# A change to a kernel

A Trainium2 kernel in raw Bass. Each change is traced through the code before it is run; then its result is given, and at the end why.

## The inputs

The reference program's inputs, by name, type and shape:

~~~text
x: float32 [50000, 96]
src: int32 [25000]
dst: int32 [25000]
edge_attr_4: float32 [25000, 4]
edge_attr_96: float32 [25000, 96]
L0_gnn_W_edge: float32 [96, 96]
L0_gnn_b_edge: float32 [96]
L0_gnn_eps: float32 []
L0_gnn_W1: float32 [96, 96]
L0_gnn_b1: float32 [96]
L0_gnn_W2: float32 [96, 96]
L0_gnn_b2: float32 [96]
L1_gnn_W_node: float32 [96, 96]
L1_gnn_b_node: float32 [96]
L1_gnn_g_node: float32 [96]
L1_gnn_beta_node: float32 [96]
L1_gnn_W_edge: float32 [4, 96]
L1_gnn_b_edge: float32 [96]
L1_gnn_g_edge: float32 [96]
L1_gnn_beta_edge: float32 [96]
L1_gnn_W_msg: float32 [288, 96]
L1_gnn_b_msg: float32 [96]
L1_gnn_g_msg: float32 [96]
L1_gnn_beta_msg: float32 [96]
~~~

## The kernel

This version passes the check below. Parts that the changes do not touch are left out, as marked.

~~~python
from contextlib import ExitStack
import concourse.bass as bass
from concourse import mybir
FP32 = mybir.dt.float32
BF16 = mybir.dt.bfloat16
INT32 = mybir.dt.int32
ALU = mybir.AluOpType
ACT = mybir.ActivationFunctionType
AX = mybir.AxisListType
P = 128
NODES, EDGES, C, CE = 50000, 25000, 96, 4
LN_EPS = BN_EPS = 1e-5
G = 4
W = G * P
NT = -(-NODES // W) * G
NG = NT // G
ET = -(-EDGES // P)
EG = ET // G
TILES = NT + 1
DUMP = NT - 1
EDGES_LAST = EDGES - (ET - 1) * P
EW_LAST = EDGES - (EG - 1) * W
# ... lines 23 to 29 stand in the diff
def done(g):
    return g + 1 + START
def ago(g, n):
    return g + 1 + START - n
def landed(turn):
    return 16 * (turn + 1)
def pairs_landed(g, pair=0):
    return 16 * (g * 2 + pair)
class Step:
    def __init__(self, it, pos, unroll, count=None):
        self.it, self.pos, self.unroll, self.count = it, pos, unroll, count
    def group(self, lag):
        return self.it * self.unroll + (self.pos - lag)
    def slot(self, lag, depth=2):
        return (self.pos - lag) % depth
    def turn(self, lag, depth=2):
        return self.it * (self.unroll // depth) + (self.pos - lag) // depth
    def live(self, lag):
        return self.count is None or 0 <= self.group(lag) < self.count
    def last(self, lag):
        return self.count is not None and self.group(lag) == self.count - 1
    def again(self, lag, n=2):
        return self.count is None or self.group(lag) >= n
def run_steps(eng, count, lag, step, unroll):
    first, last = lag // unroll + 1, count // unroll
    for t in range(first * unroll):
        step(Step(t // unroll, t % unroll, unroll, count))
    with eng.Fori(first, last) as it:
        for pos in range(unroll):
            step(Step(it, pos, unroll))
    for t in range(last * unroll, count + lag):
        step(Step(t // unroll, t % unroll, unroll, count))
def settle_waits(eng, mark):
    eng.sem_inc(mark, 1)
class Phase:
# ... lines 65 to 72 left out
    def sb(self, name, shape, dt=FP32):
        return self.stack.enter_context(self.nc.sbuf_tensor(f"{self.name}_{name}", shape, dt))
    def ps(self, name, shape, dt=FP32):
        return self.stack.enter_context(self.nc.psum_tensor(f"{self.name}_ps_{name}", shape, dt))
    def sem(self, name):
        return self.stack.enter_context(self.nc.semaphore(f"{self.name}_{name}"))
    def sems(self, name, n=2):
        return [self.sem(f"{name}{i}") for i in range(n)]
    def count(self, name):
        s = self.sem(name)
        self.counts.append(s)
        return s
# ... lines 85 to 89 left out
def span(start, n):
    return slice(start, start + n) if isinstance(start, int) else bass.ds(start, n)
def tiles(g, n=G):
    return span(g * G, n)
def per_tile(a):
    return a.rearrange("p (t o) -> p t o", o=1).broadcast_to([P, a.shape[1], C])
def edge_phase_0(nc, d, k):
    with Phase(nc, "e0") as ph:
# ... lines 98 to 107 left out
        first = ph.sb("first_mask", [P, 2, 2 * P])
# ... lines 109 to 114 left out
        sd = ph.sb("std", [P, 2, 3 * G])
# ... lines 116 to 119 left out
        shift = ph.sb("shift", [P, 2, G])
# ... lines 121 to 136 left out
        rows_made, ones_made = ph.sem("rows_made"), ph.sem("ones_made")
# ... lines 138 to 141 left out
        std_made, rs_made, nb_made = ph.count("std_made"), ph.count("rs_made"), ph.count("nb_made")
# ... lines 143 to 147 left out
        pool_mark, dve_mark = ph.sem("pool_mark"), ph.sem("dve_mark")
        xrows = d["x"].rearrange("p t c -> (p t) c")
        aggrows = d["agg0"].rearrange("p t c -> (p t) c")
        LAG = 6
        def steps(eng, step):
            run_steps(eng, EG, LAG, step, 4)
        with nc.Block() as block:
# ... lines 155 to 165 left out
                def step(t):
                    if t.live(0):
                        g, s = t.group(0), t.slot(0)
                        sp.wait_ge(ef_made, ago(g, 2))
                        sp.dma_start(ea4T[:, s, :], d["ea4T"][:, span(g * W, W)]).then_inc(ea4_in[s], 16)
                        sp.wait_ge(bn_made, ago(g, 2))
                        sp.dma_start(k.R[:, span(g * 2 * G, 2 * G), :], d["x"][:, span(g * 2 * G, 2 * G), :]).then_inc(x_in[s], 16)
                    if t.live(2):
                        g, s = t.group(2), t.slot(2)
                        sp.wait_ge(pre_made, ago(g, 2))
                        sp.dma_start(eaT[0:C, s, :], d["eaT"][:, span(g * W, W)]).then_inc(ea_in[s], 16)
                        sp.wait_ge(earlier_made, ago(g, 2))
                        sp.dma_start(dr[:, s, :], d["dst_row"][:, span(g * W, W)].broadcast_to([P, W])).then_inc(dr_in[s], 16)
# ... lines 179 to 231 left out
                def step(t):
                    for half in range(2):
                        if t.live(6):
                            for j in (2 * half, 2 * half + 1):
                                scatter(t, j)
                        if t.live(0):
                            for j in (2 * half, 2 * half + 1):
                                gather(t, j)
# ... lines 240 to 243 left out
            def _(dve):
# ... lines 245 to 266 left out
                def step(t):
# ... lines 268 to 314 left out
                    if t.live(4):
                        g, s = t.group(4), t.slot(4)
                        for j in range(G):
                            n = (j % 2 + 1) * P
                            at = (j // 2) * 2 * P
                            last = V.scalar_tensor_tensor(junk[:, j, 0:n], dr[:, s, at:at + n], k.dst_f[:, span(g * G + j, 1)],
# ... lines 321 to 330 left out
            def _(act):
                A = nc.scalar
# ... lines 333 to 363 left out
            def _(pe):
                T = nc.tensor
# ... lines 366 to 368 left out
                def step(t):
# ... lines 370 to 378 left out
                    if t.live(2):
# ... lines 380 to 382 left out
                        T.matmul(ps_ef[s][:, :], k.w_ef[:, :], ea4T[:, s, :], start=True, stop=True).then_inc(ef_made, 1)
                    if t.live(5):
# ... lines 385 to 388 left out
                        for j in range(G):
                            for u in range(2):
                                i = j // 2 * 2 + u
                                last = T.matmul(ps_tot[s][:, j, :], S[:, s, i, (j % 2) * P:(j % 2 + 1) * P], msg[:, s, i, :],
                                                start=(u == 0), stop=(u == 1))
                        last.then_inc(tot_made, 1)
                steps(pe, step)
def node_phase(nc, d, k):
# ... lines 397 to 403 stand in the diff
        nm = ph.sb("less_mean", [P, 2, G])
        sd = ph.sb("std", [P, 2, G])
        rs = ph.sb("rstd", [P, 2, G])
        h1 = ph.sb("h1", [P, 4, G, C])
# ... lines 408 to 411 left out
        fold = ph.sb("ef_fold", [C, C1])
        ps_T = [ph.ps(f"T{s}", [C1, W]) for s in range(2)]
        ps_1 = [ph.ps(f"w1{s}", [C, W]) for s in range(2)]
        ps_2 = [ph.ps(f"w2{s}", [P, G, C]) for s in range(2)]
# ... lines 416 to 422 stand in the diff
        w2_made, x1_made, bn_made, mv_made = (ph.count(n) for n in ("w2_made", "x1_made", "bn_made", "mv_made"))
        nm_made, std_made, relu_made, rs_made = (ph.count(n) for n in ("nm_made", "std_made", "relu_made", "rs_made"))
        h1_made = [ph.sem(f"h1_made{s}") for s in range(2)]
        pool_mark, dve_mark, act_mark = ph.sem("pool_mark"), ph.sem("dve_mark"), ph.sem("act_mark")
        LAG = 11
        def steps(eng, step):
            run_steps(eng, NG, LAG, step, 4)
        with nc.Block() as block:
            @block.sync
            def _(sp):
                sp.wait_ge(zero_made, 1)
                sp.dma_start(d["agg1"][:, NT:TILES, :], zero[:, 0:TILES - NT, :]).then_inc(agg1_zeroed, 16)
                sp.dma_start(d["h1"][:, NT:TILES, :], zero[:, 0:TILES - NT, :]).then_inc(agg1_zeroed, 16)
                def step(t):
                    if t.live(11):
                        g, s = t.group(11), t.slot(11, 4)
                        sp.wait_ge(h1_made[t.slot(11)], t.turn(11) + 1)
                        sp.dma_start(d["h1"][:, tiles(g), :], h1[:, s, :, :]).then_inc(h1_out[s], 16)
                    if t.live(0):
                        g, s = t.group(0), t.slot(0, 4)
                        sp.wait_ge(T_made, ago(g, 4))
                        sp.dma_start(agg[:, s, :, :], d["agg0"][:, tiles(g), :]).then_inc(agg_in[s], 16)
                        if t.pos % 2 == 0:
                            sp.dma_start(d["agg1"][:, tiles(g, 2 * G), :], zero[:, :, :]).then_inc(agg1_zeroed, 16)
# ... lines 447 to 463 stand in the diff
                    if t.live(2):
                        g, s = t.group(2), t.slot(2, 4)
                        pool.wait_ge(h0_made, done(g))
                        pool.wait_ge(agg_in[s], landed(t.turn(2, 4)))
                        pool.tensor_tensor(agg[:, s, :, 0:C], h0[:, t.slot(2), :, :], agg[:, s, :, 0:C], ALU.add).then_inc(hh_made, 1)
                    if t.live(0):
                        g, s = t.group(0), t.slot(0)
                        pool.wait_ge(hh_made, ago(g, 2))
                        pool.tensor_tensor(h0[:, s, :, :], k.R[:, tiles(g), :], per_tile(k.mean[:, tiles(g)]), ALU.subtract).then_inc(less_made, 1)
                    if t.live(10) and not t.slot(10):
# ... lines 474 to 476 left out
                        pool.tensor_tensor(h1[:, t.slot(10, 4), :, :], h1[:, t.slot(10, 4), :, :], per_tile(rs[:, s, :]), ALU.mult).then_inc(h1_made[s], 1)
                steps(pool, step)
            @block.scalar
            def _(act):
# ... lines 481 to 487 stand in the diff
                        act.wait_ge(nm_made, done(g))
                        act.wait_ge(rs_made, ago(g, 2))
                        A.activation(sd[:, s, :], mv[:, s, :, 1], ACT.Sqrt, bias=k.ln_eps[:, :]).then_inc(std_made, 1)
                        act.wait_ge(h1_out[t.slot(9, 4)], landed(t.turn(9, 4)))
                        for j in range(G):
                            last = A.activation(h1[:, t.slot(9, 4), j, :], k.R[:, span(g * G + j, 1), :], ACT.Relu, bias=nm[:, s, j:j + 1])
                        last.then_inc(relu_made, 1)
                    if t.live(4):
# ... lines 496 to 503 stand in the diff
                        act.wait_ge(w2_made, ago(g, 2))
                        A.activation(r1T[0:C, s, :], ps_1[s][:, :], ACT.Relu, bias=k.b1[:, :]).then_inc(r1_made, 1)
                steps(act, step)
            @block.vector
# ... lines 508 to 514 stand in the diff
                dve.wait_ge(setup, 2)
                V.tensor_tensor(efa[:, :], efa[:, :], k.bn_gb[:, 2:3], ALU.mult).then_inc(setup, 1)
                dve.wait_ge(setup, 3)
                V.tensor_scalar(fold[:, 0:C], k.ident[0:C, 0:C], efa[:, :], None, ALU.mult)
                V.tensor_tensor(fold[:, C:C1], efmv[:, 0:1], efa[:, :], ALU.mult).then_inc(setup, 1)
                dve.wait_ge(setup, 4)
                V.tensor_tensor(fold[:, C:C1], k.bn_gb[:, 3:4], fold[:, C:C1], ALU.subtract).then_inc(setup, 1)
                dve.wait_ge(fold_made, 1)
                V.tensor_copy(k.w_ef_msg[0:C, :], ps_f[0:C, :])
                V.tensor_tensor(k.w_ef_msg[C:C1, :], ps_f[C:C1, :], k.b_msg[C:C1, :], ALU.add)
                def step(t):
                    if t.live(8):
                        g, s = t.group(8), t.slot(8)
                        dve.wait_ge(w2_made, done(g))
                        V.tensor_tensor(k.R[:, tiles(g), :], ps_2[s][:, :, :], k.R[:, tiles(g), :], ALU.add).then_inc(x1_made, 1)
# ... lines 530 to 554 left out
                    if t.live(10) and t.slot(10):
# ... lines 556 to 558 left out
                        V.tensor_tensor(h1[:, t.slot(10, 4), :, :], h1[:, t.slot(10, 4), :, :], per_tile(rs[:, s, :]), ALU.mult).then_inc(h1_made[s], 1)
                    if t.live(8):
                        g, s = t.group(8), t.slot(8)
                        dve.wait_ge(mv_made, done(g))
                        V.tensor_scalar(nm[:, s, :], mv[:, s, :, 0], -1.0, None, ALU.mult).then_inc(nm_made, 1)
                steps(dve, step)
            @block.tensor
            def _(pe):
# ... lines 567 to 573 stand in the diff
                        pe.wait_ge(r1_made, done(g))
                        pe.wait_ge(x1_made, ago(g, 2))
                        for j in range(G):
                            last = T.matmul(ps_2[s][:, j, :], r1T[:, s, j * P:(j + 1) * P], k.w2[:, :], start=True, stop=True)
                        last.then_inc(w2_made, 1)
                    if t.live(3):
                        g, s = t.group(3), t.slot(3)
                        pe.wait_ge(hh_made, done(g))
                        pe.wait_ge(hhT_made, ago(g, 2))
# ... lines 583 to 585 left out
                    if t.live(5):
# ... lines 587 to 589 left out
                        T.matmul(ps_1[s][:, :], k.w1[:, :], hhT[0:C, s, :], start=True, stop=True).then_inc(w1_made, 1)
                steps(pe, step)
def edge_phase_1(nc, d, k):
    with Phase(nc, "e1") as ph:
        hs = ph.sb("h_src", [P, 4, G, C])
        hd = ph.sb("h_dst", [P, 4, G, C])
        ea4T = ph.sb("ea4T", [CE, 2, W])
        dr = ph.sb("dst_row", [P, 2, W], INT32)
        hsT = ph.sb("h_srcT", [C, W])
        hdT = ph.sb("h_dstT", [C, W])
        efT = ph.sb("efT", [C1, W])
        msg = ph.sb("msg", [P, 2, G, C1])
        S = ph.sb("same_dst", [P, 2, G, 2 * P])
# ... lines 603 to 657 stand in the diff
                pool.memset(msg[:, :, :, C:C1], 1.0).then_inc(ones_made, 1)
                pool.memset(nothing[:, :], 0.0).then_inc(nothing_made, 1)
                for v in range(2):
                    pool.sem_inc(uT_out[v], 16)
                def gather(t, j):
                    g, s = t.group(0), t.slot(0, 4)
                    if j == 0:
# ... lines 665 to 667 left out
                        settle_waits(pool, pool_mark)
# ... lines 669 to 683 left out
                def step(t):
                    for half in range(2):
                        if t.live(0):
                            for j in (2 * half, 2 * half + 1):
                                gather(t, j)
                        if t.live(4):
                            for j in (2 * half, 2 * half + 1):
                                scatter(t, j)
                steps(pool, step)
                for u in range(2):
                    pool.wait_ge(scattered[u], pairs_landed(EG))
            @block.vector
            def _(dve):
                V = nc.vector
                V.memset(efT[C:C1, :], 1.0).then_inc(ones_made, 1)
                def indices(t):
                    g, s = t.group(0), t.slot(0, 4)
                    if t.again(0, 4):
                        dve.wait_ge(hs_in[s], 16 * G * t.turn(0, 4))
                        dve.wait_ge(hd_in[s], 16 * G * t.turn(0, 4))
# ... lines 704 to 723 stand in the diff
                        for j in range(G):
# ... lines 725 to 730 stand in the diff
                            for u in range(2):
# ... lines 732 to 749 stand in the diff
                        act.wait_ge(m_made, done(g))
                        act.wait_ge(tot_made, ago(g, 2))
                        A.activation(msg[:, s, :, 0:C], ps_m[:, :, :], ACT.Relu).then_inc(msg_made, 1)
                    if t.live(2):
                        g = t.group(2)
                        act.wait_ge(s_made, done(g))
                        act.wait_ge(m_made, ago(g, 1))
# ... lines 757 to 762 stand in the diff
                        if t.again(3):
# ... lines 764 to 776 stand in the diff
                T = nc.tensor
                pe.wait_ge(nothing_made, 1)
                pe.wait_ge(ones_made, 2)
                T.matmul(ps_gram[:, :], nothing[:, 0:C], nothing[:, :], start=True, stop=False)
                def transposes(to, of, s, made):
                    for j in range(G):
# ... lines 783 to 797 stand in the diff
                        pe.wait_ge(sT_out, done(g))
# ... lines 799 to 801 left out
                        for j in range(G):
# ... lines 803 to 808 stand in the diff
                        pe.wait_ge(sT_out, ago(g, 1))
                        transposes(ps_s, hs, s, s_made)
                        pe.wait_ge(hd_in[s], 16 * G * (t.turn(2, 4) + 1))
                        pe.wait_ge(dT_out, ago(g, 1))
                        transposes(ps_d, hd, s, d_made)
# ... lines 814 to 821 stand in the diff
                        for j in range(G):
                            r = EDGES_LAST if j == G - 1 and t.last(3) else P
# ... lines 824 to 829 stand in the diff
                            for u in range(2):
                                i = j // 2 * 2 + u
# ... lines 832 to 861 stand in the diff
        LAG = 5
        def steps(eng, step):
            run_steps(eng, NG, LAG, step, 4)
# ... lines 865 to 877 stand in the diff
                ph.prime(pool)
                for out in y_out:
                    pool.sem_inc(out, 16)
                def step(t):
                    if t.live(4):
                        g, s = t.group(4), t.slot(4, 4)
                        pool.wait_ge(sum_made, done(g))
                        pool.wait_ge(scaled, done(g))
                        pool.tensor_tensor(y[:, s, :, :], y[:, s, :, :], agg[:, s, :, :], ALU.add).then_inc(y_made, 1)
                steps(pool, step)
            @block.vector
            def _(dve):
                V = nc.vector
                n = 0
                def settle(ins):
                    nonlocal n
# ... lines 894 to 917 stand in the diff
                    if t.live(3):
                        g, s = t.group(3), t.slot(3, 4)
                        dve.wait_ge(ps_made, done(g))
                        dve.wait_ge(y_out[s], landed(t.turn(3, 4)))
                        V.tensor_tensor(y[:, s, :, :], ps_y[t.slot(3)][:, :, :], k.R[:, tiles(g), :], ALU.add).then_inc(sum_made, 1)
                    if t.live(2):
                        g, s = t.group(2), t.slot(2, 4)
                        dve.wait_ge(agg_in[s], landed(t.turn(2, 4)))
                        V.tensor_tensor(agg[:, s, :, :], agg[:, s, :, :], a_rows, ALU.mult).then_inc(scaled, 1)
                steps(dve, step)
            @block.scalar
# ... lines 929 to 935 stand in the diff
                        act.wait_ge(y_made, done(g))
                        act.dma_start(d["out"][:, tiles(g), :], y[:, s, :, :]).then_inc(y_out[s], 16)
                steps(act, step)
                for s in range(4):
                    act.wait_ge(y_out[s], landed(-(-(NG - s) // 4)))
            @block.tensor
            def _(pe):
# ... lines 943 to 957 stand in the diff
    with Phase(nc, "all") as ph:
        k = Kept()
        k.R = ph.sb("x", [P, NT, C])
        k.rstd = ph.sb("rstd", [P, NT])
        k.mean = ph.sb("mean", [P, NT])
# ... lines 963 to 966 left out
        k.ident = ph.sb("ident", [P, P])
        k.ln_eps = ph.sb("ln_eps", [P, 1])
# ... lines 969 to 975 left out
        k.w_node = ph.sb("w_node", [C, C])
        k.b_node = ph.sb("b_node", [C, 1])
# ... lines 978 to 980 left out
        k.bn_gb = ph.sb("bn_gb", [C, 6])
        k.ef_bn = ph.sb("ef_bn", [C, EG, 6])
        k.u_bn = ph.sb("u_bn", [C, NG, 6])
        k.gram = ph.sb("gram", [C, C1])
# ... lines 985 to 988 left out
def kernel(x, src, dst, edge_attr_4, edge_attr_96, L0_gnn_W_edge, L0_gnn_b_edge, L0_gnn_eps, L0_gnn_W1, L0_gnn_b1,
# ... lines 990 to 1010 left out
    arrays = {
# ... lines 1012 to 1021 left out
        "bn_gb": np.concatenate([column(a) for a in (L1_gnn_g_node, L1_gnn_beta_node, L1_gnn_g_edge, L1_gnn_beta_edge,
# ... lines 1023 to 1026 left out
    d = {n: nc.dram_tensor(f"in_{n}", a.shape, mybir.dt.from_np(a.dtype), kind="ExternalInput").ap()
         for n, a in arrays.items()}
# ... lines 1029 to 1035 stand in the diff
    return np.asarray(got).transpose(1, 0, 2).reshape(NT * P, C)[:NODES]
~~~

## The check

Each version is built for the chip and then run in the instruction-level simulator with its race detector on. The run must end, and the outputs must be finite and agree with the reference within bounds. A version can fail by a data race, a semaphore race, a deadlock, NaN or inf, wrong values, a read of memory that it has not written, or a refusal by the build. The simulator fills memory that was never written with NaN and refuses most reads of bytes that still belong to an earlier tile. The race detector takes semaphore waits and drains, with what follows from them, as order. Queue order serves between TensorE's matmuls and transposes, except in the row-tile case below; on another engine it does not order a compute instruction's write after an earlier compute instruction's read, whatever the distance. It also counts as data races, when nothing orders them, two engines on one PSUM bank and 32-partition quadrant, reads included; two matmuls from different row tiles of one tiling mode into one bank and quadrant; and two Pool instructions in which different Q7 cores both read or both write the same 16 partitions, the cores being counted from each operand's start partition. A wait on an engine's compute instruction covers its earlier compute instructions. Most reads of SBUF or PSUM bytes last written under another tensor's name are refused, padding included.

## Change 1, to the kernel above

~~~diff
--- before.py
+++ after.py
@@ -23,7 +23,6 @@
 NW_LAST = NODES - (NG - 1) * W
 assert ET % G == 0 and G == 4 and DUMP * P >= NODES and NG == 2 * EG
 C1 = C + 1
-DEGREE, ONES, UROWS = C, C + 1, C + 2
 ZN = 72
 ZW = TILES * C1 // ZN
 START = 4
@@ -397,7 +396,7 @@
     with Phase(nc, "n0") as ph:
         h0 = ph.sb("h0", [P, 2, G, C])
         agg = ph.sb("agg", [P, 4, G, C1])
-        hhT = ph.sb("hhT", [UROWS, 2, W])
+        hhT = ph.sb("hhT", [C1, 2, W])
         r1T = ph.sb("r1T", [C1, 2, W])
         bn = ph.sb("bn", [P, 2, G, 6])
         mv = ph.sb("mean_var", [P, 2, G, 2])
@@ -416,7 +415,7 @@
         ps_f = ph.ps("fold", [C1, C])
         setup = ph.sem("setup")
         std_ef, fold_made, zero_made, ones_made = (ph.sem(n) for n in ("std_ef", "fold_made", "zero_made", "ones_made"))
-        agg_in, h1_out, rows_out = ph.sems("agg_in", 4), ph.sems("h1_out", 4), ph.sems("rows_out")
+        agg_in, h1_out, deg_out = ph.sems("agg_in", 4), ph.sems("h1_out", 4), ph.sems("deg_out")
         agg1_zeroed = ph.sem("agg1_zeroed")
         less_made, h0_made, hh_made = ph.count("less_made"), ph.count("h0_made"), ph.count("hh_made")
         T_made, hhT_made, w1_made, r1_made = (ph.count(n) for n in ("T_made", "hhT_made", "w1_made", "r1_made"))
@@ -447,17 +446,17 @@
                     if t.live(5):
                         g, s = t.group(5), t.slot(5)
                         sp.wait_ge(hhT_made, done(g))
-                        sp.dma_start(d["uT"][DEGREE:UROWS, span(g * W, W)], hhT[DEGREE:UROWS, s, :]).then_inc(rows_out[s], 16)
+                        sp.dma_start(d["deg"][:, span(g * W, W)], hhT[C:C1, s, :]).then_inc(deg_out[s], 16)
                 steps(sp, step)
                 sp.wait_ge(agg1_zeroed, 16 * (NG // 2 + 2))
                 for s in range(4):
                     sp.wait_ge(h1_out[s], landed(-(-(NG - s) // 4)))
                 for s in range(2):
-                    sp.wait_ge(rows_out[s], landed(NG // 2))
+                    sp.wait_ge(deg_out[s], landed(NG // 2))
             @block.gpsimd
             def _(pool):
                 ph.prime(pool)
-                for out in h1_out + rows_out:
+                for out in h1_out + deg_out:
                     pool.sem_inc(out, 16)
                 pool.memset(zero[:, :, :], 0.0).then_inc(zero_made, 1)
                 def step(t):
@@ -481,7 +480,7 @@
                 A = nc.scalar
                 act.wait_ge(setup, 1)
                 A.activation(efsd[:, :], efmv[:, 1:2], ACT.Sqrt, bias=k.ln_eps[0:C, :]).then_inc(std_ef, 1)
-                act.wait_ge(ones_made, 2)
+                act.wait_ge(ones_made, 1)
                 def step(t):
                     if t.live(9):
                         g, s = t.group(9), t.slot(9)
@@ -496,8 +495,8 @@
                         g, s = t.group(4), t.slot(4)
                         act.wait_ge(T_made, done(g))
                         act.wait_ge(w1_made, ago(g, 2))
-                        act.wait_ge(rows_out[s], landed(t.turn(4)))
-                        A.copy(hhT[0:C1, s, :], ps_T[s][:, :]).then_inc(hhT_made, 1)
+                        act.wait_ge(deg_out[s], landed(t.turn(4)))
+                        A.copy(hhT[:, s, :], ps_T[s][:, :]).then_inc(hhT_made, 1)
                     if t.live(6):
                         g, s = t.group(6), t.slot(6)
                         act.wait_ge(w1_made, done(g))
@@ -508,7 +507,6 @@
             def _(dve):
                 V = nc.vector
                 V.memset(r1T[C:C1, :, :], 1.0).then_inc(ones_made, 1)
-                V.memset(hhT[C:UROWS, :, :], 1.0).then_inc(ones_made, 1)
                 V.bn_aggr(efmv[:, :], k.ef_bn[:, :, :]).then_inc(setup, 1)
                 dve.wait_ge(std_ef, 1)
                 V.reciprocal(efa[:, :], efsd[:, :]).then_inc(setup, 1)
@@ -567,7 +565,7 @@
                 T = nc.tensor
                 pe.wait_ge(setup, 5)
                 T.matmul(ps_f[:, :], fold[:, :], k.w_msg[:, 2, :], start=True, stop=True).then_inc(fold_made, 1)
-                pe.wait_ge(ones_made, 2)
+                pe.wait_ge(ones_made, 1)
                 def step(t):
                     if t.live(7):
                         g, s = t.group(7), t.slot(7)
@@ -603,55 +601,100 @@
         tot = ph.sb("tot", [P, 2, G, C])
         gidx = ph.sb("gather_idx", [P, 4, 2, G], INT32)
         sidx = ph.sb("scatter_idx", [P, 2, G], INT32)
-        h1 = ph.sb("h1", [P, 2, G, C])
+        node_in = ph.sb("node_in", [P, 4, W])
         h1T = ph.sb("h1T", [C, 2, W])
         uT = ph.sb("uT", [C, 2, W])
+        st = ph.sb("mean_var", [C, 2])
+        sd = ph.sb("std", [C, 1])
+        scale = ph.sb("scale", [C, 1])
+        fold = ph.sb("fold", [C, C1])
+        w_out = ph.sb("w_out", [C1, C])
         nothing = ph.sb("nothing", [P, C1])
         ps_s = ph.ps("sT", [C, W])
         ps_d = ph.ps("dT", [C, W])
         ps_ef = ph.ps("ef", [C, W])
         ps_m = ph.ps("m", [P, G, C])
         ps_tot = ph.ps("tot", [P, G, C])
-        ps_hT = ph.ps("hT", [C, W])
-        ps_u = ph.ps("u", [C, W])
+        ps_n = [ph.ps(f"node{s}", [P, W]) for s in range(2)]
+        ps_hT, ps_u = ps_n[0][0:C, :], ps_n[1][0:C, :]
         ps_gram = ph.ps("gram", [C, C1])
         ones_made, nothing_made = ph.sem("ones_made"), ph.sem("nothing_made")
         ea4_in, dr_in, scattered = (ph.sems(n) for n in ("ea4_in", "dr_in", "scattered"))
         hs_in, hd_in = ph.sems("hs_in", 4), ph.sems("hd_in", 4)
-        h1_in, uT_out = ph.sems("h1_in"), ph.sems("uT_out")
+        h1_in, uT_in, uT_out = ph.sems("h1_in", 4), ph.sems("uT_in", 4), ph.sems("uT_out")
         gidx_made, sidx_made, S_made, sT_out, dT_out = (ph.count(n) for n in ("gidx_made", "sidx_made", "S_made", "sT_out", "dT_out"))
         s_made, d_made, ef_made, ef_out = (ph.count(n) for n in ("s_made", "d_made", "ef_made", "ef_out"))
         m_made, msg_made, tot_made, tot_out = (ph.count(n) for n in ("m_made", "msg_made", "tot_made", "tot_out"))
         hT_made, hT_out, u_made, uT_made, ubn_made = (ph.count(n) for n in ("hT_made", "hT_out", "u_made", "uT_made", "ubn_made"))
-        gram_made = ph.sem("gram_made")
+        sum_made, y_made = ph.count("sum_made"), ph.count("y_made")
+        gram_made, aggr_made, std_made, folded, fold_made, w_made, row_made = (
+            ph.sem(n) for n in ("gram_made", "aggr_made", "std_made", "folded", "fold_made", "w_made", "row_made"))
         pool_mark, dve_mark = ph.sem("pool_mark"), ph.sem("dve_mark")
         hrows = d["h1"].rearrange("p t c -> (p t) c")
         aggrows = d["agg1"].rearrange("p t c -> (p t) c")
         LAG = 4
+        U, Y, Y_AT = 4, 5, 28
+        U_END = -(-NG // U) + 1
+        assert U_END + 2 <= Y_AT and Y_AT % 4 == 0 and 16 * Y <= NG <= (EG + LAG - Y_AT) * Y
         def steps(eng, step):
-            run_steps(eng, EG, LAG, step, 4)
+            def written_out(first, end):
+                for t in range(first, end):
+                    step(Step(t // 4, t % 4, 4, EG))
+            def loop(first, end, part):
+                with eng.Fori(first // 4, end // 4) as it:
+                    for pos in range(4):
+                        t = Step(it, pos, 4)
+                        t.part = part
+                        step(t)
+            written_out(0, 8)
+            loop(8, 24, "u")
+            written_out(24, Y_AT)
+            loop(Y_AT, Y_AT + 16, "y")
+            written_out(Y_AT + 16, EG + LAG)
+        def u_group(t, lag, v):
+            u = t.group(lag) * U + v
+            if t.count is None:
+                return u if t.part == "u" else None
+            return u if 0 <= u < NG else None
+        def y_group(t, lag, v):
+            y = (t.group(lag) - Y_AT) * Y + v
+            if t.count is None:
+                return y if t.part == "y" else None
+            return y if 0 <= y < NG else None
+        def y_slot(t, lag, v, depth):
+            return ((t.pos - lag) * Y + v) % depth
+        def y_turn(t, lag, v, depth):
+            return t.it * (4 * Y // depth) + ((t.pos - lag) * Y + v) // depth - Y_AT * Y // depth
         with nc.Block() as block:
             @block.sync
             def _(sp):
                 def step(t):
-                    if t.live(2):
-                        for v in range(2):
-                            u = t.group(2) * 2 + v
-                            sp.wait_ge(uT_made, done(u))
-                            sp.dma_start(d["uT"][0:C, span(u * W, W)], uT[:, v, :]).then_inc(uT_out[v], 16)
                     if t.live(0):
                         g, s = t.group(0), t.slot(0)
-                        for v in range(2):
-                            u = g * 2 + v
-                            sp.wait_ge(hT_made, ago(u, 2))
-                            sp.dma_start(h1[:, v, :, :], d["h1"][:, tiles(u), :]).then_inc(h1_in[v], 16)
                         sp.wait_ge(ef_made, ago(g, 2))
                         sp.dma_start(ea4T[:, s, :], d["ea4T"][:, span(g * W, W)]).then_inc(ea4_in[s], 16)
                         sp.wait_ge(S_made, ago(g, 2))
                         sp.dma_start(dr[:, s, :], d["dst_row"][:, span(g * W, W)].broadcast_to([P, W])).then_inc(dr_in[s], 16)
+                    for v in range(U):
+                        u = u_group(t, 1, v)
+                        if u is not None:
+                            sp.wait_ge(uT_made, done(u))
+                            sp.dma_start(d["uT"][:, span(u * W, W)], uT[:, v % 2, :]).then_inc(uT_out[v % 2], 16)
+                        u = u_group(t, 0, v)
+                        if u is not None:
+                            sp.wait_ge(hT_made, ago(u, 4))
+                            sp.dma_start(node_in[:, v, 0:G * C].rearrange("p (t c) -> p t c", c=C), d["h1"][:, tiles(u), :]).then_inc(h1_in[v], 16)
+                    for v in range(Y):
+                        y = y_group(t, -1, v)
+                        if y is not None:
+                            if isinstance(y, int) and y == 0:
+                                for w in range(2):
+                                    sp.wait_ge(uT_out[w], landed(NG // 2))
+                                sp.wait_ge(row_made, 1)
+                            sp.wait_ge(sum_made, ago(y, 4))
+                            s = y_slot(t, -1, v, 4)
+                            sp.dma_start(node_in[0:C, s, :], d["uT"][:, span(y * W, W)]).then_inc(uT_in[s], 16)
                 steps(sp, step)
-                for v in range(2):
-                    sp.wait_ge(uT_out[v], landed(EG))
             @block.gpsimd
             def _(pool):
                 ph.prime(pool)
@@ -704,20 +747,54 @@
                         settle_waits(dve, dve_mark)
                     V.tensor_copy(gidx[:, s, 0, :], k.src_row[:, tiles(g)])
                     V.tensor_copy(gidx[:, s, 1, :], k.dst_row[:, tiles(g)]).then_inc(gidx_made, 1)
+                def h1_copy(t, v):
+                    u = u_group(t, 1, v)
+                    if u is not None:
+                        dve.wait_ge(hT_made, done(u))
+                        dve.wait_ge(u_made, ago(u, 2))
+                        V.tensor_copy(h1T[:, v % 2, :], ps_hT).then_inc(hT_out, 1)
+                def u_stats(t, v):
+                    u = u_group(t, 1, v)
+                    if u is not None:
+                        dve.wait_ge(uT_made, done(u))
+                        settle_waits(dve, dve_mark)
+                        cols = NW_LAST if isinstance(u, int) and u == NG - 1 else W
+                        V.bn_stats(k.u_bn[:, span(u, 1), :], uT[:, v % 2, 0:cols]).then_inc(ubn_made, 1)
+                def add(t, v):
+                    y = y_group(t, 0, v)
+                    if y is not None:
+                        dve.wait_ge(sum_made, done(y))
+                        ps = ps_n[y_slot(t, 0, v, 2)][:, 0:G * C].rearrange("p (t c) -> p t c", c=C)
+                        V.tensor_tensor(k.R[:, tiles(y), :], ps, k.R[:, tiles(y), :], ALU.add).then_inc(y_made, 1)
+                def statistics():
+                    dve.wait_ge(ubn_made, done(NG - 1))
+                    V.bn_aggr(st[:, :], k.u_bn[:, :, :]).then_inc(aggr_made, 1)
+                    dve.wait_ge(hT_made, done(NG - 1))
+                    V.memset(node_in[C:C1, :, :], 1.0).then_inc(row_made, 1)
+                def batch_norm():
+                    dve.wait_ge(std_made, 1)
+                    V.reciprocal(scale[:, :], sd[:, :]).then_inc(folded, 1)
+                    dve.wait_ge(folded, 1)
+                    V.tensor_tensor(scale[:, :], scale[:, :], k.bn_gb[:, 0:1], ALU.mult).then_inc(folded, 1)
+                    dve.wait_ge(folded, 2)
+                    V.tensor_scalar(fold[:, 0:C], k.ident[0:C, 0:C], scale[:, :], None, ALU.mult)
+                    V.tensor_tensor(fold[:, C:C1], st[:, 0:1], scale[:, :], ALU.mult).then_inc(folded, 1)
+                    dve.wait_ge(folded, 3)
+                    V.tensor_tensor(fold[:, C:C1], k.bn_gb[:, 1:2], fold[:, C:C1], ALU.subtract).then_inc(folded, 1)
+                    dve.wait_ge(fold_made, 1)
+                    V.tensor_copy(w_out[:, :], ps_n[0][0:C1, 0:C]).then_inc(w_made, 1)
                 def step(t):
                     if t.live(0):
                         indices(t)
+                    h1_copy(t, 0)
+                    add(t, 0)
                     if t.live(2):
                         g, s = t.group(2), t.slot(2)
                         dve.wait_ge(d_made, done(g))
                         dve.wait_ge(m_made, ago(g, 1))
                         V.tensor_copy(hdT[:, :], ps_d[:, :]).then_inc(dT_out, 1)
-                    if t.live(1):
-                        for v in range(2):
-                            u = t.group(1) * 2 + v
-                            dve.wait_ge(hT_made, done(u))
-                            dve.wait_ge(u_made, ago(u, 2))
-                            V.tensor_copy(h1T[:, v, :], ps_hT[:, :]).then_inc(hT_out, 1)
+                    h1_copy(t, 1)
+                    add(t, 1)
                     if t.live(2):
                         dve.wait_ge(dr_in[s], landed(t.turn(2)))
                         dve.wait_ge(tot_made, ago(g, 2))
@@ -725,6 +802,10 @@
                             pair = dr[:, s, (j // 2) * 2 * P:(j // 2 + 1) * 2 * P]
                             last = V.tensor_scalar(S[:, s, j, :], pair, k.dst_f[:, span(g * G + j, 1)], None, ALU.is_equal)
                         last.then_inc(S_made, 1)
+                    u_stats(t, 0)
+                    h1_copy(t, 2)
+                    add(t, 2)
+                    u_stats(t, 1)
                     if t.live(3):
                         g, s = t.group(3), t.slot(3)
                         if t.again(3):
@@ -732,18 +813,28 @@
                                 dve.wait_ge(scattered[u], pairs_landed(g - 1))
                         settle_waits(dve, dve_mark)
                         V.tensor_copy(sidx[:, s, :], k.scatter_row[:, tiles(g)]).then_inc(sidx_made, 1)
-                    if t.live(1):
-                        for v in range(2):
-                            u = t.group(1) * 2 + v
-                            dve.wait_ge(uT_made, done(u))
-                            settle_waits(dve, dve_mark)
-                            V.bn_stats(k.u_bn[:, span(u, 1), :], uT[:, v, 0:NW_LAST if v and t.last(1) else W]).then_inc(ubn_made, 1)
+                    h1_copy(t, 3)
+                    add(t, 3)
+                    u_stats(t, 2)
+                    u_stats(t, 3)
+                    add(t, 4)
+                    if t.count is not None and t.group(0) == Y_AT - 2:
+                        statistics()
+                    if t.count is not None and t.group(0) == Y_AT - 1:
+                        batch_norm()
                 steps(dve, step)
                 dve.wait_ge(gram_made, 1)
                 V.tensor_copy(k.gram[:, :], ps_gram[:, :])
             @block.scalar
             def _(act):
                 A = nc.scalar
+                def features(t, v):
+                    u = u_group(t, 1, v)
+                    if u is not None:
+                        act.wait_ge(u_made, done(u))
+                        act.wait_ge(ubn_made, ago(u, 2))
+                        act.wait_ge(uT_out[v % 2], landed(t.group(1) * (U // 2) + v // 2))
+                        A.activation(uT[:, v % 2, :], ps_u, ACT.Relu, bias=k.b_node[:, :]).then_inc(uT_made, 1)
                 def step(t):
                     if t.live(3):
                         g, s = t.group(3), t.slot(3)
@@ -757,6 +848,8 @@
                         A.copy(hsT[:, :], ps_s[:, :]).then_inc(sT_out, 1)
                         act.wait_ge(ef_made, done(g))
                         A.activation(efT[0:C, :], ps_ef[:, :], ACT.Relu, bias=k.b_ef[:, :]).then_inc(ef_out, 1)
+                    features(t, 0)
+                    features(t, 1)
                     if t.live(3):
                         g, s = t.group(3), t.slot(3)
                         act.wait_ge(tot_made, done(g))
@@ -764,13 +857,11 @@
                             for w in range(2):
                                 act.wait_ge(scattered[w], pairs_landed(g - 1))
                         A.copy(tot[:, s, :, :], ps_tot[:, :, :]).then_inc(tot_out, 1)
-                    if t.live(1):
-                        for v in range(2):
-                            u = t.group(1) * 2 + v
-                            act.wait_ge(u_made, done(u))
-                            act.wait_ge(ubn_made, ago(u, 2))
-                            act.wait_ge(uT_out[v], landed(t.group(1)))
-                            A.activation(uT[:, v, :], ps_u[:, :], ACT.Relu, bias=k.b_node[:, :]).then_inc(uT_made, 1)
+                    features(t, 2)
+                    features(t, 3)
+                    if t.count is not None and t.group(0) == Y_AT - 2:
+                        act.wait_ge(aggr_made, 1)
+                        A.activation(sd[:, :], st[:, 1:2], ACT.Sqrt, bias=k.ln_eps[0:C, :]).then_inc(std_made, 1)
                 steps(act, step)
             @block.tensor
             def _(pe):
@@ -783,15 +874,29 @@
                         last = T.transpose(to[:, j * P:(j + 1) * P], of[:, s, j, :], k.ident[:, :])
                     last.then_inc(made, 1)
                 def node_T(t, v):
-                    u = t.group(1) * 2 + v
-                    pe.wait_ge(h1_in[v], landed(t.group(1)))
-                    pe.wait_ge(hT_out, ago(u, 1))
-                    transposes(ps_hT, h1, v, hT_made)
+                    u = u_group(t, 1, v)
+                    if u is not None:
+                        pe.wait_ge(h1_in[v], landed(t.group(1)))
+                        pe.wait_ge(hT_out, ago(u, 1))
+                        for j in range(G):
+                            last = T.transpose(ps_hT[:, j * P:(j + 1) * P], node_in[:, v, j * C:(j + 1) * C], k.ident[:, :])
+                        last.then_inc(hT_made, 1)
                 def node_mm(t, v):
-                    u = t.group(1) * 2 + v
-                    pe.wait_ge(hT_out, done(u))
-                    pe.wait_ge(uT_made, ago(u, 1))
-                    T.matmul(ps_u[:, :], k.w_node[:, :], h1T[:, v, :], start=True, stop=True).then_inc(u_made, 1)
+                    u = u_group(t, 1, v)
+                    if u is not None:
+                        pe.wait_ge(hT_out, done(u))
+                        pe.wait_ge(uT_made, ago(u, 1))
+                        T.matmul(ps_u, k.w_node[:, :], h1T[:, v % 2, :], start=True, stop=True).then_inc(u_made, 1)
+                def node_sum(t, v):
+                    y = y_group(t, 0, v)
+                    if y is not None:
+                        s = y_slot(t, 0, v, 4)
+                        pe.wait_ge(uT_in[s], landed(y_turn(t, 0, v, 4)))
+                        pe.wait_ge(y_made, ago(y, 2))
+                        for j in range(G):
+                            last = T.matmul(ps_n[y_slot(t, 0, v, 2)][:, j * C:(j + 1) * C], node_in[0:C1, s, j * P:(j + 1) * P], w_out[:, :],
+                                            start=True, stop=True)
+                        last.then_inc(sum_made, 1)
                 def step(t):
                     if t.live(3):
                         g, s = t.group(3), t.slot(3)
@@ -803,6 +908,8 @@
                             for n, (x, w) in enumerate(((hsT, k.w_msg[:, 0, :]), (hdT, k.w_msg[:, 1, :]), (efT, k.w_ef_msg[:, :]))):
                                 last = T.matmul(ps_m[:, j, :], x[:, j * P:(j + 1) * P], w, start=(n == 0), stop=(n == 2))
                         last.then_inc(m_made, 1)
+                    node_T(t, 0)
+                    node_sum(t, 0)
                     if t.live(2):
                         g, s = t.group(2), t.slot(2, 4)
                         pe.wait_ge(hs_in[s], 16 * G * (t.turn(2, 4) + 1))
@@ -814,8 +921,9 @@
                         pe.wait_ge(ea4_in[t.slot(2)], landed(t.turn(2)))
                         pe.wait_ge(ef_out, ago(g, 1))
                         T.matmul(ps_ef[:, :], k.w_ef[:, :], ea4T[:, t.slot(2), :], start=True, stop=True).then_inc(ef_made, 1)
-                    if t.live(1):
-                        node_T(t, 0)
+                    node_mm(t, 0)
+                    node_T(t, 1)
+                    node_sum(t, 1)
                     if t.live(3):
                         g, s = t.group(3), t.slot(3)
                         pe.wait_ge(msg_made, done(g))
@@ -824,6 +932,10 @@
                             last = T.matmul(ps_gram[:, :], msg[0:r, s, j, 0:C], msg[0:r, s, j, :], start=False, stop=(r < P))
                         if t.last(3):
                             last.then_inc(gram_made, 1)
+                    node_mm(t, 1)
+                    node_T(t, 2)
+                    node_sum(t, 2)
+                    if t.live(3):
                         pe.wait_ge(S_made, done(g))
                         pe.wait_ge(tot_out, ago(g, 1))
                         for j in range(G):
@@ -832,30 +944,35 @@
                                 last = T.matmul(ps_tot[:, j, :], S[:, s, i, (j % 2) * P:(j % 2 + 1) * P], msg[:, s, i, 0:C],
                                                 start=(u == 0), stop=(u == 1))
                         last.then_inc(tot_made, 1)
-                    if t.live(1):
-                        node_T(t, 1)
-                        for v in range(2):
-                            node_mm(t, v)
+                    node_mm(t, 2)
+                    node_T(t, 3)
+                    node_sum(t, 3)
+                    node_mm(t, 3)
+                    node_sum(t, 4)
+                    if t.count is not None and t.group(0) == Y_AT - 1:
+                        pe.wait_ge(folded, 4)
+                        T.matmul(ps_n[0][0:C1, 0:C], fold[:, :], k.ident[0:C, 0:C], start=True, stop=True).then_inc(fold_made, 1)
+                        pe.wait_ge(w_made, 1)
                 steps(pe, step)
 def final_phase(nc, d, k):
     with Phase(nc, "f") as ph:
         agg = ph.sb("agg", [P, 4, G, C])
-        uT = ph.sb("uT", [UROWS, 4, W])
+        deg = ph.sb("degree", [1, 2, 2 * W])
         y = ph.sb("y", [P, 4, G, C])
-        st = ph.sb("stats", [C, 2, 2])
+        st = ph.sb("stats", [C, 2])
         tmp = ph.sb("tmp", [C, C])
-        sd = ph.sb("std", [C, 2])
-        scale = ph.sb("scale", [C, 2])
-        shift = ph.sb("shift", [C, 2])
-        fold = ph.sb("fold", [C, UROWS])
+        mean_sq = ph.sb("mean_squared", [C, 1])
+        sd = ph.sb("std", [C, 1])
+        scale = ph.sb("scale", [C, 1])
+        shift = ph.sb("shift", [C, 1])
         a_col = ph.sb("scale_column", [C, P])
         a_row = ph.sb("scale_row", [P, C])
-        w = ph.sb("w_out", [UROWS, C])
-        ps_f = ph.ps("fold", [UROWS, C])
+        c_row = ph.sb("shift_row", [1, C])
+        ps_c = ph.ps("shift_row", [1, C])
         ps_a = ph.ps("scale_row", [P, C])
         ps_y = [ph.ps(f"y{s}", [P, G, C]) for s in range(2)]
-        setup, std_made, fold_made = (ph.sem(n) for n in ("setup", "std_made", "fold_made"))
-        agg_in, uT_in, y_out = ph.sems("agg_in", 4), ph.sems("uT_in", 4), ph.sems("y_out", 4)
+        setup, std_made, rows_made = (ph.sem(n) for n in ("setup", "std_made", "rows_made"))
+        agg_in, deg_in, y_out = ph.sems("agg_in", 4), ph.sems("deg_in"), ph.sems("y_out", 4)
         scaled, ps_made, sum_made, y_made = (ph.count(n) for n in ("scaled", "ps_made", "sum_made", "y_made"))
         pool_mark, dve_mark = ph.sem("pool_mark"), ph.sem("dve_mark")
         SETUP = 9
@@ -865,13 +982,17 @@
         with nc.Block() as block:
             @block.sync
             def _(sp):
+                def degrees(g, s):
+                    sp.wait_ge(ps_made, ago(g + 1, 4))
+                    sp.dma_start(deg[:, s, :], d["deg"][:, span(g * W, 2 * W)]).then_inc(deg_in[s], 16)
+                degrees(0, 0)
                 def step(t):
                     if t.live(0):
                         g, s = t.group(0), t.slot(0, 4)
                         sp.wait_ge(y_made, ago(g, 4))
                         sp.dma_start(agg[:, s, :, :], d["agg1"][:, tiles(g), :]).then_inc(agg_in[s], 16)
-                        sp.wait_ge(ps_made, ago(g, 4))
-                        sp.dma_start(uT[:, s, :], d["uT"][:, span(g * W, W)]).then_inc(uT_in[s], 16)
+                    if t.pos % 2 == 1 and t.live(-1):
+                        degrees(t.group(-1), t.slot(-1, 4) // 2)
                 steps(sp, step)
             @block.gpsimd
             def _(pool):
@@ -894,24 +1015,20 @@
                     n += 1
                     ins.then_inc(setup, 1)
                     dve.wait_ge(setup, n)
-                V.bn_aggr(st[:, 0, :], k.u_bn[:, :, :])
-                V.tensor_scalar(st[:, 1, 0:1], k.gram[:, C:C1], 1.0 / EDGES, None, ALU.mult)
+                V.tensor_scalar(st[:, 0:1], k.gram[:, C:C1], 1.0 / EDGES, None, ALU.mult)
                 settle(V.tensor_tensor(tmp[:, :], k.gram[:, 0:C], k.ident[0:C, 0:C], ALU.mult))
-                settle(V.reduce_sum(st[:, 1, 1:2], tmp[:, :], AX.X))
-                settle(V.tensor_tensor(sd[:, 1:2], st[:, 1, 0:1], st[:, 1, 0:1], ALU.mult))
-                settle(V.scalar_tensor_tensor(st[:, 1, 1:2], st[:, 1, 1:2], 1.0 / EDGES, sd[:, 1:2], ALU.mult, ALU.subtract))
+                settle(V.reduce_sum(sd[:, :], tmp[:, :], AX.X))
+                settle(V.tensor_tensor(mean_sq[:, :], st[:, 0:1], st[:, 0:1], ALU.mult))
+                settle(V.scalar_tensor_tensor(st[:, 1:2], sd[:, :], 1.0 / EDGES, mean_sq[:, :], ALU.mult, ALU.subtract))
                 dve.wait_ge(std_made, 1)
                 settle(V.reciprocal(scale[:, :], sd[:, :]))
-                settle(V.tensor_tensor(scale[:, :], scale[:, :], k.bn_gb[:, 0:5:4], ALU.mult))
-                settle(V.tensor_tensor(shift[:, :], st[:, :, 0], scale[:, :], ALU.mult))
-                settle(V.tensor_tensor(shift[:, :], k.bn_gb[:, 1:6:4], shift[:, :], ALU.subtract))
-                V.tensor_scalar(fold[:, 0:C], k.ident[0:C, 0:C], scale[:, 0:1], None, ALU.mult)
-                V.tensor_copy(fold[:, DEGREE:DEGREE + 1], shift[:, 1:2])
-                V.tensor_copy(fold[:, ONES:ONES + 1], shift[:, 0:1])
-                settle(V.tensor_copy(a_col[:, :], scale[:, 1:2].broadcast_to([C, P])))
+                settle(V.tensor_tensor(scale[:, :], scale[:, :], k.bn_gb[:, 4:5], ALU.mult))
+                settle(V.tensor_tensor(shift[:, :], st[:, 0:1], scale[:, :], ALU.mult))
+                settle(V.tensor_tensor(shift[:, :], k.bn_gb[:, 5:6], shift[:, :], ALU.subtract))
+                settle(V.tensor_copy(a_col[:, :], scale[:, 0:1].broadcast_to([C, P])))
                 assert n == SETUP
-                dve.wait_ge(fold_made, 1)
-                V.tensor_copy(w[:, :], ps_f[:, :])
+                dve.wait_ge(rows_made, 1)
+                V.tensor_copy(c_row[:, :], ps_c[:, :])
                 settle(V.tensor_copy(a_row[:, :], ps_a[:, :]))
                 a_rows = a_row[:, :].rearrange("p (o c) -> p o c", o=1).broadcast_to([P, G, C])
                 def step(t):
@@ -929,7 +1046,7 @@
             def _(act):
                 A = nc.scalar
                 act.wait_ge(setup, 4)
-                A.activation(sd[:, :], st[:, :, 1], ACT.Sqrt, bias=k.ln_eps[0:C, :]).then_inc(std_made, 1)
+                A.activation(sd[:, :], st[:, 1:2], ACT.Sqrt, bias=k.ln_eps[0:C, :]).then_inc(std_made, 1)
                 def step(t):
                     if t.live(5):
                         g, s = t.group(5), t.slot(5, 4)
@@ -943,15 +1060,16 @@
                 T = nc.tensor
                 pe.wait_ge(setup, SETUP)
                 T.matmul(ps_a[:, :], a_col[:, :], k.ident[0:C, 0:C], start=True, stop=True)
-                T.matmul(ps_f[:, :], fold[:, :], k.ident[0:C, 0:C], start=True, stop=True).then_inc(fold_made, 1)
+                T.matmul(ps_c[:, :], shift[:, :], k.ident[0:C, 0:C], start=True, stop=True).then_inc(rows_made, 1)
                 pe.wait_ge(setup, SETUP + 1)
                 def step(t):
                     if t.live(2):
                         g, s = t.group(2), t.slot(2, 4)
-                        pe.wait_ge(uT_in[s], landed(t.turn(2, 4)))
+                        pe.wait_ge(deg_in[s // 2], landed(t.turn(2, 4)))
                         pe.wait_ge(sum_made, ago(g, 2))
                         for j in range(G):
-                            last = T.matmul(ps_y[t.slot(2)][:, j, :], uT[:, s, j * P:(j + 1) * P], w[:, :], start=True, stop=True)
+                            at = (s % 2) * W + j * P
+                            last = T.matmul(ps_y[t.slot(2)][:, j, :], deg[:, s // 2, at:at + P], c_row[:, :], start=True, stop=True)
                         last.then_inc(ps_made, 1)
                 steps(pe, step)
 def gnn_kernel(nc, d):
@@ -1029,7 +1147,8 @@
     d["agg0"] = nc.dram_tensor("agg0", (P, TILES, C1), FP32, kind="Internal").ap()
     d["agg1"] = nc.dram_tensor("agg1", (P, TILES, C), FP32, kind="Internal").ap()
     d["h1"] = nc.dram_tensor("h1", (P, TILES, C), FP32, kind="Internal").ap()
-    d["uT"] = nc.dram_tensor("uT", (UROWS, NT * P), FP32, kind="Internal").ap()
+    d["uT"] = nc.dram_tensor("uT", (C, NT * P), FP32, kind="Internal").ap()
+    d["deg"] = nc.dram_tensor("deg", (1, NT * P), FP32, kind="Internal").ap()
     d["out"] = nc.dram_tensor("out", (P, NT, C), FP32, kind="ExternalOutput").ap()
     gnn_kernel(nc, d)
     got = run_bass_kernel_spmd(nc, [{f"in_{n}": a for n, a in arrays.items()}], core_ids=[0]).results[0]["out"]
~~~

### Trace

1. The diff, hunk by hunk.
 - Constants: `DEGREE, ONES, UROWS` go.
 - Node phase: `hhT` becomes `[C1, 2, W]`, `rows_out` becomes `deg_out`, row 96 goes to `d["deg"]`, the `hhT` memset goes, and `ones_made` waits drop to 1.
 - Edge phase 1, allocation: `node_in` replaces `h1`. `ps_n[0]` and `ps_n[1]` hold `ps_hT` and `ps_u`. Small fold tiles and new semaphores appear.
 - Edge phase 1, schedule: two loops. Node groups `u` run 4 per step, and new groups `y` run 5 per step from step 28.
 - Sync, DVE, ACT and PE: `u` work is spread over the step. New are `statistics`, `batch_norm`, `node_sum` and `add` into `k.R`.
 - Final phase: `deg` and `c_row` replace `uT` and `w`. The node normalisation leaves.
 - DRAM: `uT` is `(C, NT*P)` and `deg` is `(1, NT*P)`.

2. Constants. NG=98, NT=392, EG=49. U_END=26, so 28<=28 holds. 80<=98<=(49+4-28)*5=125 holds.

3. Node phase. Does any wait want a second `ones_made`? ACT and PE both wait for 1, and `r1T`'s memset gives it. `A.copy(hhT[:, s, :], ps_T[s][:, :])` fills all 97 rows, so the deleted memset leaves nothing unwritten. `deg_out` is primed with 16. The copy waits `landed(t.turn(4))`, which is the prime plus all earlier stores of the slot. The end wait is 16*50 = 16+49*16. Group 97 ends at column 50176 = NT*P. Closed.

4. Step coverage. Written out 0..7, loop `it`=2..5 (steps 8..23), written 24..27, loop `it`=7..10 (28..43), written 44..52. All 53 steps occur. In the loops the edge lags give groups 4..43, all valid. Loads of `u` go 4t..4t+3. Step 24 gives 96 and 97, and lag 1 computes them at step 25, written out. `y` at lag -1 starts at step 27 with y=0..4. Step 43 gives 80..84, and step 46 gives 95..97. Sums at lag 0 end in step 47. No group is missed or out of range.

5. `y` indices. y_slot drops `it*20` and 140, both multiples of 4. y_turn at step 28, v=0: 7*5+0-35=0. At step 31, v=4, y=19: 35+19//4-35=4=19//4. Lag -1 at pos 3 gives 20+v, slot v%4, right for y=5(t-27)+v.

6. `u` pipeline at step 10 (u=36..39).
 - The load of 36+v waited `hT_made` for u-4, the slot's last reader. `h1_in[v]` reaches `landed(9)`=160 after ten loads, so it counts exactly.
 - `h1T[v%2]` waits `u_made` u-2. `ps_hT` waits `hT_out` u-1, and `ps_u` waits `uT_made` u-1.
 - `uT[v%2]` waits `ubn_made` u-2 and `landed(t.group(1)*(U//2)+v//2)`. For u=38: 16*(18+1+1)=320, that is the prime plus the 19 even stores 0..36. Right.

7. Can these waits form a ring? SP in step t first needs `ef_made` of t-2, made by PE after `node_T(t,0)`, and `S_made` of t-2, made by DVE after `h1_copy(t,1)`. That copy needs `node_T(t,1)`, after `node_mm(t,0)`, which needs only `hT_out` and last step's `uT_made`. SP then issues store (t,0). ACT `features(t,2)` needs that store and `u_stats(t,0)`; the latter follows S on DVE and needs only `features(t,0)`. `tot_made`, which stands before `features(t,2)` on ACT, comes on PE before `node_mm(t,2)` and needs `msg_made` and the previous `tot_out`. `node_T(t,3)` needs `hT_out` of (t,2), and `node_mm(t,3)` needs `features(t,2)`. Every arrow points backward; closed.

8. Variables across the split blocks. The PE `tot` block has no new `g, s`. The gram block's `g, s = t.group(3), t.slot(3)` is the last assignment before it, and the helpers keep their own locals. DVE's second `live(2)` likewise keeps the first's pair. Closed.

9. Hand-over to `y`. At step 26 DVE waits `ubn_made` and `hT_made` for 97, aggregates, then `V.memset(node_in[C:C1, :, :], 1.0)`. Could a transpose still read row 96, or an h1 load still write it? PE waited `h1_in` before each transpose, and `hT_made` covers all of them. SP at step 27 waits `uT_out` at 16*50 for both slots and `row_made` before the first load. DRAM reads follow all stores, and the loads follow all transposes. The load writes rows 0:96 over 512 columns and the memset row 96, so `node_in[0:C1, s, ...]` is fully written.

10. Fold. ACT's square root follows `aggr_made`. DVE then runs reciprocal, scaling, fold and shift, each dependent pair separated by `folded` 1, 2, 3. PE waits 4 and writes `ps_n[0][0:C1, 0:C]`. DVE waits `fold_made`, copies to `w_out`, and PE waits `w_made`. The fold is [96,97], the identity [96,96], the output [97,96]. Was ACT's last read of `ps_n[1]` ordered with `node_sum(28,1)`? `uT_made` → `u_stats` → `folded` → PE orders it.

11. `y` waits. At step 27 v=4, SP waits `sum_made` >= 5, the sum of y=0, which PE issues in step 28. Does PE need SP for anything before that? Step 27 ends on `w_made`, from DVE. Step 28's `live(3)` uses inputs of step 27, and `uT_in[0]` was issued at v=0. SP's step-28 edge loads are used from step 30. In general SP's v=4 wait needs only `node_sum(t+1,0)`, which stands before PE's `live(2)`. No ring. `node_sum(t,2)` needs `add(t,0)`, `node_sum(t,3)` needs `add(t,1)` and `node_sum(t,4)` needs `add(t,2)`, each already reachable on DVE. `y_made` u-2 keeps PE off a bank DVE reads, the hazard the Trainium skill's PSUM page counts per bank and quadrant. Each four-column-block group uses single start=True matmuls, so clearing `has_written` bits loses no sum.

12. `uT_in[s]` overlap? The next load of a slot waits for `sum_made` of y-4, issued by PE after its wait on that semaphore. One DMA per semaphore in flight, as the skill's DMA page asks. Closed.

13. Values. `add` puts u*scale + beta - mean*scale into `k.R`, once per tile for y 0..97. `bn_stats` uses NW_LAST=336 for u=97, an int at step 25. The final phase keeps only the degree term, so nothing is counted twice.

14. Final setup. Settles: tmp, reduce_sum, mean_sq, variance, reciprocal, scale, shift, shift, a_col = 9 = SETUP. ACT waits 4, the variance write, and overwrites `sd` after its reader. `c_row` precedes settle 10, which PE awaits. `ps_c` is [1,96] from `shift` [96,1].

15. `degrees`. Loads for g=0,2,4.. alternate slots 0,1. g=4 comes at step 3 and waits `ps_made` 6, group 1, the slot's last reader. PE's group 1 runs in its step 3 from the first load, so no ring. `landed(t.turn(2, 4))` is 16*(g//4+1), one load per slot per four groups. Step 95 loads 96 and 97; step 97 is not live. Closed.

16. Space. PSUM: s, d, ef, m, tot, two node, gram = 8 banks, as before. SBUF edge phase 1 grows by 8192-3072+8+4+4+388+384=5908 bytes. Printed tiles with likely sizes for the hidden ones put the old total near 217,500 bytes and the new one near 223,400. The old figure already exceeds the 208 KiB that the SBUF page calls usable, so that figure is not what binds here. The new one stays under 224 KiB (229,376). The hidden allocations leave some doubt.

17. Weighing. No fault was met. The riskiest new access is the reuse of `node_in` for `uT` loads plus the ones row, closed by `sp.wait_ge(row_made, 1)` behind `dve.wait_ge(hT_made, done(NG - 1))`. Residual risk lies in SBUF space and hidden lines. The forecast is a pass.

Verdict before the run: it passes the check (chance of passing: 84 in 100).

### Result

The version passed the check.

## Why change 1 passed

A near version read memory that it had not written, or went out of bounds:

~~~text
RuntimeError: Attempt to read data for sbuf tensor e1_w_out (id: 98) accessed memory that's uninitialized
~~~

From that version to this one:

~~~diff
--- before.py
+++ after.py
@@ -782,8 +782,7 @@
                     dve.wait_ge(folded, 3)
                     V.tensor_tensor(fold[:, C:C1], k.bn_gb[:, 1:2], fold[:, C:C1], ALU.subtract).then_inc(folded, 1)
-                def step(t):
-                    if t.count is not None and t.group(0) == Y_AT:
-                        dve.wait_ge(fold_made, 1)
-                        V.tensor_copy(w_out[:, :], ps_n[0][0:C1, 0:C]).then_inc(w_made, 1)
+                    dve.wait_ge(fold_made, 1)
+                    V.tensor_copy(w_out[:, :], ps_n[0][0:C1, 0:C]).then_inc(w_made, 1)
+                def step(t):
                     if t.live(0):
                         indices(t)
@@ -893,6 +892,4 @@
                     if y is not None:
                         s = y_slot(t, 0, v, 4)
-                        if isinstance(y, int) and y == 0:
-                            pe.wait_ge(w_made, 1)
                         pe.wait_ge(uT_in[s], landed(y_turn(t, 0, v, 4)))
                         pe.wait_ge(y_made, ago(y, 2))
@@ -956,4 +953,5 @@
                         pe.wait_ge(folded, 4)
                         T.matmul(ps_n[0][0:C1, 0:C], fold[:, :], k.ident[0:C, 0:C], start=True, stop=True).then_inc(fold_made, 1)
+                        pe.wait_ge(w_made, 1)
                 steps(pe, step)
 def final_phase(nc, d, k):
~~~

Python tests such as `t.count is not None` are settled while the instructions are emitted. `Step(it, pos, 4)` inside `Fori` has count `None`, so one-time work placed by such a test must fall in a written-out step. `written_out(24, Y_AT)` covers steps 24 to 27, and `loop(Y_AT, Y_AT + 16, "y")` starts at 28. This version calls `batch_norm()` and issues the fold matmul under `t.group(0) == Y_AT - 1`, step 27. The copy into `w_out` follows `dve.wait_ge(fold_made, 1)`, and PE ends its step 27 on `pe.wait_ge(w_made, 1)`. Only then does step 28 run the first `node_sum`, which reads `w_out[:, :]`.

The near version tied the copy to `t.count is not None and t.group(0) == Y_AT`. Step 28 exists only in the loop, so that copy was never emitted. Its PE guard `isinstance(y, int) and y == 0` was also never true: at lag 0, y=0 falls in step 28, and `y_group` gives an integer only in written-out steps. With neither write nor wait, the matmul read unwritten bytes, as the message says of `e1_w_out`. The deciding rule comes from the code; the refusal of the read comes from the message.

On a chip. No chip run of this version is shown, and a pass in the simulator leaves that open.

The trace in hindsight. The forecast was right. Steps 4, 10 and 11 together decided it: steps 24..27 are written out, the fold ends in `w_out`, and "Step 27 ends on `w_made`". None of them says that the `t.count` guard would emit nothing one step later, and step 17 ranks `node_in` as the riskiest access instead. One slip: step 11 says "`y_made` u-2 keeps PE off a bank DVE reads"; the wait is `ago(y, 2)`, so y-2. The other numbers recount correctly, among them `sum_made` 5, `uT_out` 320 and 800, nine settles and 5908 bytes. Step 16's totals of 217,500 and 223,400 rested on left-out allocations. The pass settles that the build found space, though not those totals.

To carry over. When one-time work is placed by a Python test on the step number in a schedule of written-out steps and `Fori` loops, check that the chosen step is a written-out one, for both the producer and the matching wait.
